# A change to a kernel

A Trainium2 kernel in raw Bass. Each change is traced through the code before it is run; then its result is given, and at the end why.

## The inputs

The reference program's inputs, by name, type and shape:

~~~text
x: float32 [3125, 16]
src: int32 [103125]
dst: int32 [103125]
edge_attr_16: float32 [103125, 16]
edge_type_8: int32 [103125]
L0_gnn_W_msg: float32 [16, 256]
L0_gnn_b_msg: float32 [256]
L0_gnn_W_attn: float32 [16, 256]
L0_gnn_b_attn: float32 [256]
L1_gnn_W1: float32 [8, 16, 16]
L1_gnn_root1: float32 [16, 16]
L1_gnn_b1: float32 [16]
L1_gnn_W2: float32 [8, 16, 16]
L1_gnn_root2: float32 [16, 16]
L1_gnn_b2: float32 [16]
~~~

## The kernel

This version passes the check below. Parts that the changes do not touch are left out, as marked.

~~~python
import concourse.bass as bass
from concourse import mybir
from contextlib import ExitStack
F32 = mybir.dt.float32
F16 = mybir.dt.float16
BF16 = mybir.dt.bfloat16
I32 = mybir.dt.int32
U8 = mybir.dt.uint8
ALU = mybir.AluOpType
ACT = mybir.ActivationFunctionType
X = mybir.AxisListType.X
NODES = 3125
EDGES = 103125
FEATS = 16
RELATIONS = 8
CHANNELS = FEATS * FEATS
EPS = 1e-5
SLOTS = 8
BLOCKS = -(-((EDGES + NODES * (SLOTS - 1)) // SLOTS) // 128)
RING = 3
BLOCKS += -BLOCKS % RING
ROWS = BLOCKS * 128
RUN = SLOTS * FEATS
ACT_PARTS = ((0, 0, FEATS), (1, 0, FEATS))
VEC_SLOTS = tuple(range(len(ACT_PARTS), SLOTS))
NP, NB = 125, 25
CUTS, CUT = 275, 375
PIECES = 6
CODED = PIECES * FEATS + 3
COLS = RING * SLOTS
CHUNK_EDGES = 128 * COLS
MORE = 1
LAST_CHUNK = (EDGES - MORE * 128) // CHUNK_EDGES
LAST_COLS = -(-((EDGES - MORE * 128) % CHUNK_EDGES + SLOTS) // 128)
ALL_EDGES = MORE * 128 + LAST_CHUNK * CHUNK_EDGES + LAST_COLS * 128
AHEAD = 2
SECOND_EARLY = 8
CODE_WORDS = -(-CODED // 2)
X_AT, IDS_AT = CODE_WORDS, CODE_WORDS + FEATS
RECORD = IDS_AT + 2
TABLE_TURNS, MATRIX_TURNS = 7, 12
TABLE_AFTER = (1, 3, 5, 6, 8, 10, 11)
LAPS = -(-BLOCKS // (TABLE_TURNS + MATRIX_TURNS))
TABLE = BLOCKS * TABLE_TURNS // (TABLE_TURNS + MATRIX_TURNS)
MATRIX = BLOCKS - TABLE
PAGES = 128 // FEATS
WITHIN = -(-NODES // PAGES)
LINES = WITHIN // 128
TAIL = WITHIN - LINES * 128
TAIL_AT = 32
assert TAIL <= TAIL_AT
ACT_LINES = (LINES - 1, LINES)
VEC_LINES = tuple(range(LINES - 1))
HELD = SLOTS * 128
CHUNKS, CHUNK = 2, HELD // 2
LOWEST = -1e37
NO_TYPE = 15.0
# ... lines 58 to 60 left out
    def __init__(self, eng, sem):
        self.eng, self.sem, self.n = eng, sem, 0
    def __call__(self, instruction):
        instruction.then_inc(self.sem, 1)
        self.n += 1
        self.eng.wait_ge(self.sem, self.n)
def at_least(eng, sem, value):
    if not isinstance(value, int) or value > 0:
        eng.wait_ge(sem, value)
def build(nc, d, out):
    ctx = ExitStack()
    with ctx:
        def sb(name, shape, dt=F32):
            return ctx.enter_context(nc.sbuf_tensor(name, shape, dt))
        in_use = []
        def sem(name):
            in_use.append(nc.alloc_semaphore(name=name))
            return in_use[-1]
        def sems(name):
            return [sem(f"{name}{u}") for u in range(RING)]
        def phase_ends():
            nc.all_engine_barrier()
            nc.clear_and_free_semaphores(in_use)
            in_use.clear()
            nc.all_engine_barrier()
        m = Tensors()
        m.row_table = nc.dram_tensor("row_table", (BLOCKS, 2 * 128), F32, kind="Internal").ap()
        m.records = nc.dram_tensor("records", (ALL_EDGES, RECORD), F32, kind="Internal").ap()
        m.row_peaks = nc.dram_tensor("row_peaks", (ROWS, CHANNELS), F32, kind="Internal").ap()
        m.row_sums = nc.dram_tensor("row_sums", (ROWS + 1, 4 * 128), F32, kind="Internal").ap()
        m.fact_table = nc.dram_tensor("fact_table", (MATRIX, 2 * HELD), F16, kind="Internal").ap()
        m.inverse_table = nc.dram_tensor("inverse_table", (MATRIX, RELATIONS, 128), F32, kind="Internal").ap()
        m.node_table = [nc.dram_tensor(f"node_table{k}", (PAGES * WITHIN, FEATS), F32, kind="Internal").ap() for k in range(2)]
        m.projected = [nc.dram_tensor(f"projected{k}", (NODES * RELATIONS, FEATS), F32, kind="Internal").ap() for k in range(2)]
        m.row_aggs = [nc.dram_tensor(f"row_aggs{k}", (ROWS, FEATS), F32, kind="Internal").ap() for k in range(2)]
# ... lines 96 to 117 left out
        m.inverse_out = nc.alloc_semaphore(name="inverse_out")
# ... lines 119 to 127 left out
        m.banks = ctx.enter_context(nc.psum_tensor("banks", [128, 8, 512], F32))
        m.psum = [m.banks[:, i, :] for i in range(8)]
        with ExitStack() as chunks:
            def chunk_sb(name, shape, dt=F32):
                return chunks.enter_context(nc.sbuf_tensor(name, shape, dt))
# ... lines 133 to 149 left out
WIDE = 112
def in_two(rows):
    return (slice(0, WIDE), slice(WIDE, rows))
def columns_of(k):
    if isinstance(k, int) and k in (0, LAST_CHUNK):
        return LAST_COLS if k else COLS + MORE
    return COLS
def chunk_at(k):
    return k * CHUNK_EDGES + (0 if isinstance(k, int) and k == 0 else MORE * 128)
def chunk_of(edge):
    return min(max(edge - MORE * 128, 0) // CHUNK_EDGES, LAST_CHUNK)
def edge_chunk(d, k):
    cols = columns_of(k)
    return d.edges[bass.ds(chunk_at(k), 128 * cols), :].rearrange("(p c) w -> p (c w)", c=cols)
def record_chunk(m, k):
    cols = columns_of(k)
    return m.records[bass.ds(chunk_at(k), 128 * cols), :].rearrange("(p c) w -> p (c w)", c=cols)
def make_rows(nc, d, m, sem):
    ctx = ExitStack()
    with ctx:
        def sb(name, shape, dt=F32):
            return ctx.enter_context(nc.sbuf_tensor(name, shape, dt))
# ... lines 172 to 175 left out
        before = sb("before", [NP, NB + 1, CUT])
# ... lines 177 to 217 left out
        heads_in, weights_in, x_in = sem("heads_in"), sem("weights_in"), sem("x_in")
# ... lines 219 to 222 left out
        CUT_GROUPS = [range(0, 4), range(4, 13), range(13, NB + 1)]
        PIECE_GROUPS = [range(0, 8), range(8, 16), range(16, 22), range(22, NB + 1)]
        MARK_GROUPS = [range(b, b + 5) for b in range(0, NB, 5)]
# ... lines 226 to 229 left out
        edges_in, first_x_in = [sem(f"first_edges_in{t}") for t in range(2)], [sem(f"first_x_in{t}") for t in range(2)]
        high_made, high_taken, mid_made, mid_taken, low_made = (sem(f"first_{x}") for x in ("high_made", "high_taken", "mid_made", "mid_taken", "low_made"))
        records_out, next_in = sem("first_records_out"), sem("next_edges_in")
# ... lines 233 to 237 left out
        with nc.Block() as block:
            def store_first(sp):
                sp.wait_ge(low_made, 1)
                sp.wait_ge(first_x_in[0], 16 * columns_of(0))
                sp.dma_start(record_chunk(m, 0), m.record[0][:, :, :].rearrange("p c w -> p (c w)")).then_inc(records_out, 16)
                sp.dma_start(m.edge_in[0][:, 0:COLS, :].rearrange("p c w -> p (c w)"), edge_chunk(d, AHEAD)).then_inc(next_in, 16)
            @block.sync
            def _(sp):
                with nc.allow_non_contiguous_dma(reason="one destination in each piece"):
                    sp.dma_start(heads_i[:, :], d.dst.rearrange("(a c) -> a c", c=CUT)[:, 0:1].rearrange("a c -> c a")).then_inc(heads_in, 16)
                for t in range(AHEAD):
                    sp.dma_start(m.edge_in[t][:, :, :].rearrange("p c w -> p (c w)"), edge_chunk(d, t)).then_inc(edges_in[t], 16)
                sp.dma_start(w_in[:, :, 0, :], d.w_attn.rearrange("k (i o) -> k i o", o=FEATS)).then_inc(weights_in, 16)
                sp.dma_start(w_in[:, :, 1, :], d.w_msg.rearrange("k (i o) -> k i o", o=FEATS)).then_inc(weights_in, 16)
                sp.dma_start(b_in[:, :, 0, :], d.b_attn.rearrange("(a i o) -> a i o", a=1, o=FEATS)).then_inc(weights_in, 16)
                sp.dma_start(b_in[:, :, 1, :], d.b_msg.rearrange("(a i o) -> a i o", a=1, o=FEATS)).then_inc(weights_in, 16)
                sp.dma_start(m.node_x[:, :, :], d.x.rearrange("(p b) f -> p b f", b=NB)).then_inc(x_in, 16)
                sp.wait_ge(parts_ready, 1)
                for row, part in enumerate((0, 1, 2, 0, 1, 0)):
# ... lines 257 to 263 left out
                sp.wait_ge(restart_out, 32)
                sp.wait_ge(records_out, 16)
                sp.wait_ge(next_in, 16)
                sp.wait_ge(low_made, AHEAD)
                sp.wait_ge(first_x_in[1], 16 * SECOND_EARLY)
                sp.wait_ge(coded_w_in, 16 * (PIECES + 3))
                sp.wait_ge(x_in, 16)
            @block.gpsimd
            def _(pool):
# ... lines 273 to 297 left out
                def fetch_x(t, columns):
                    for c in columns:
                        pool.indirect_dma_start(m.record[t][:, c, X_AT:X_AT + FEATS], None, d.x,
                                                bass.IndirectOffsetOnAxis(m.edge_in[t][:, c, FEATS:FEATS + 1], 0)).then_inc(first_x_in[t], 16)
                def take_high(t):
                    pool.wait_ge(high_made, t + 1)
                    nc.gpsimd.tensor_tensor(m.left[t][:, :, :], m.feats[t], m.coded[t][:, :, 0:FEATS], ALU.subtract).then_inc(high_taken, 1)
                def take_mid(t):
                    pool.wait_ge(mid_made, t + 1)
                    nc.gpsimd.tensor_tensor(m.left[t][:, :, :], m.left[t][:, :, :], m.coded[t][:, :, 3 * FEATS:4 * FEATS], ALU.subtract).then_inc(mid_taken, 1)
                pool.wait_ge(edges_in[0], 16)
                fetch_x(0, range(0, 3))
                for g, cuts in enumerate(CUT_GROUPS):
                    pool.wait_ge(cuts_ready, g + 1)
                    for b in cuts:
                        part = [b in pieces for pieces in PIECE_GROUPS].index(True)
                        pool.indirect_dma_start(piece[:, b, :], None, d.dst.rearrange("(a c) -> a c", c=CUT),
                                                bass.IndirectOffsetOnAxis(cut_i[:, b:b + 1], 0)).then_inc(pieces_in[part], 16)
                take_high(0)
                fetch_x(0, range(3, 14))
                take_mid(0)
                fetch_x(0, range(14, columns_of(0)))
                pool.wait_ge(edges_in[1], 16)
                take_high(1)
                fetch_x(1, range(0, 2))
# ... lines 323 to 325 left out
            def _(act):
                a = nc.scalar
                act.wait_ge(constants, 1)
                for t in range(AHEAD):
                    act.wait_ge(edges_in[t], 16)
                    a.activation(m.record_ids[t], m.edge_in[t][:, :, FEATS:], ACT.Copy)
                    a.activation(m.coded[t][:, :, 0:3 * FEATS].rearrange("p s (c f) -> p s c f", f=FEATS),
                                 m.feats[t].unsqueeze(2).broadcast_to([128, columns_of(t), 3, FEATS]), ACT.Copy).then_inc(high_made, 1)
                    act.wait_ge(high_taken, t + 1)
                    a.activation(m.coded[t][:, :, 3 * FEATS:5 * FEATS].rearrange("p s (c f) -> p s c f", f=FEATS),
                                 m.left[t][:, :, :].unsqueeze(2).broadcast_to([128, columns_of(t), 2, FEATS]), ACT.Copy).then_inc(mid_made, 1)
                    act.wait_ge(mid_taken, t + 1)
                    a.activation(m.coded[t][:, :, 5 * FEATS:6 * FEATS], m.left[t][:, :, :], ACT.Copy).then_inc(low_made, 1)
# ... lines 339 to 361 left out
            def _(dve):
# ... lines 363 to 434 left out
                v.tensor_tensor_scan(carry_t[:, 1:BLOCKS + 1], carry_t[:, 1:BLOCKS + 1], carry_t[:, 1:BLOCKS + 1], 0.0,
                                     ALU.min, ALU.min).then_inc(carry_ready, 1)
                dve.wait_ge(carry_turned, 1)
                chain(v.tensor_copy(carry[:, :], carry_ps))
# ... lines 439 to 465 left out
def attention(nc, d, m, sem, sems):
    ctx = ExitStack()
    with ctx:
        def ring(name, shape, dt=F32):
            return [ctx.enter_context(nc.sbuf_tensor(f"{name}{u}", shape, dt)) for u in range(RING)]
# ... lines 471 to 475 left out
        higher = ctx.enter_context(nc.sbuf_tensor("higher", [128, 6, FEATS, FEATS], F32))
# ... lines 477 to 481 left out
        first_peak = ctx.enter_context(nc.sbuf_tensor("first_peak", [128, CHANNELS], F32))
        prev_peak = ctx.enter_context(nc.sbuf_tensor("prev_peak", [BLOCKS, CHANNELS], F32))
        ending = ctx.enter_context(nc.sbuf_tensor("chain_ending", [BLOCKS, 2, 128], F32))
        through = ctx.enter_context(nc.sbuf_tensor("chain_through", [BLOCKS, 128], F32))
# ... lines 486 to 498 left out
        vec_made, act_made, row_peaked, peak_turned = sem("vec_made"), sem("act_made"), sem("row_peaked"), sem("peak_turned")
        halved, sums_begun = sem("halved"), sem("sums_begun")
        facts_in, peak_run, run_turned = sems("row_facts_in"), sem("peak_run"), sem("run_turned")
        run_taken, run_held, peaks_out = sem("run_taken"), sem("run_held"), sems("peaks_out")
        shifted, raised, weighed, nodes_marked, first_ready = sem("shifted"), sem("raised"), sem("weighed"), sem("nodes_marked"), sem("first_ready")
        summed, out_ready, out_stored = sem("summed"), sem("out_ready"), sems("out_stored")
        prev_cleared, first_in, prev_in, through_ready = sem("prev_cleared"), sem("first_peak_in"), sem("prev_peak_in"), sem("through_ready")
        gap_made, gap_ready, gap_raised, ending_made, ending_turned, decay_made = (sem(x) for x in ("gap_made", "gap_ready", "gap_raised", "ending_made", "ending_turned", "decay_made"))
        dve_passed = sem("dve_passed")
        edges_in, x_in = [sem(f"edges_in{t}") for t in range(2)], [sem(f"x_in{t}") for t in range(2)]
        high_made, high_taken, mid_made, mid_taken = sem("high_made"), sem("high_taken"), sem("mid_made"), sem("mid_taken")
        record_ready, records_out, sp_passed = sem("record_ready"), sem("records_out"), sem("sp_passed")
        second_x_in, second_out, fourth_edges_in = sem("second_x_in"), sem("second_out"), sem("fourth_edges_in")
        NV, NA, EARLY, BEFORE_HOLD, THREE = len(VEC_SLOTS), len(ACT_PARTS), 3, 1, 3
        def shifted_by(q, u, by):
            w = u + by
            q, u = q + w // RING, w % RING
            return q, u, q * RING + u
        def weights_of(part):
            s, low, high = part
            return m.coded_w[:, low * 2 * FEATS:high * 2 * FEATS]
        def made_at(bank, part):
            s, low, high = part
            return bank[:, 0:(high - low) * 2 * FEATS]
        def is_block(n):
            return not isinstance(n, int) or 0 <= n < BLOCKS
        def is_chunk(k):
            return not isinstance(k, int) or AHEAD <= k <= LAST_CHUNK
        LEAD, LATE = AHEAD + 1, 2
        PAIRS = (1, (LAST_CHUNK - LEAD - 1) // 2)
        PLAIN = (LAST_CHUNK - AHEAD + 1, (BLOCKS - 3) // RING)
        def steps(eng, step):
            for n in range(-RING, RING * 2 * PAIRS[0]):
                step(n // RING, n % RING, (n // RING) % 2, (n // RING + 1) // 2)
            with eng.Fori(*PAIRS) as h:
                for j in range(2):
# ... lines 535 to 543 left out
        with nc.Block() as block:
            @block.sync
            def _(sp):
                def step(q, u, j, uses):
                    qn, un, nn = shifted_by(q, u, 2)
                    p1, v1, o1 = shifted_by(q, u, -1)
                    q2, u2, n2 = shifted_by(q, u, -2)
                    if is_block(nn):
                        at_least(sp, shifted, nn - 2)
                        sp.dma_start(row_facts[un][:, :, :].rearrange("p k r -> p (k r)"),
                                     m.row_table[bass.ds(nn, 1), :].rearrange("a w -> (a w)").partition_broadcast(128)).then_inc(facts_in[un], 16)
                    if j is not None and u == 2 and is_chunk(q + AHEAD):
                        cols = columns_of(q + AHEAD)
                        full = uses if j == 0 else uses - 1
                        sp.wait_ge(x_in[j], 16 * COLS * full + 16 * cols)
                        sp.sem_inc(sp_passed, 1)
                        sp.wait_ge(record_ready, q + 1)
                        sp.dma_start(record_chunk(m, q + AHEAD), m.record[j][:, 0:cols, :].rearrange("p c w -> p (c w)")).then_inc(records_out, 16)
                        if is_chunk(q + 2 * AHEAD):
                            cols = columns_of(q + 2 * AHEAD)
                            sp.dma_start(m.edge_in[j][:, 0:cols, :].rearrange("p c w -> p (c w)"), edge_chunk(d, q + 2 * AHEAD)).then_inc(edges_in[j], 16)
                    if is_block(o1):
                        sp.wait_ge(run_taken, o1 + 1)
                        sp.dma_start(m.row_peaks[bass.ds(o1 * 128, 128), :], run[v1][:, :]).then_inc(peaks_out[v1], 16)
                    if is_block(n2):
                        sp.wait_ge(out_ready, n2 + 1)
                        sp.dma_start(m.row_sums[bass.ds(n2 * 128, 128), :], stored[u2][:, :]).then_inc(out_stored[u2], 16)
                    if isinstance(q, int) and q == 0 and u == 0:
                        sp.wait_ge(second_x_in, 16 * (COLS - SECOND_EARLY))
                        sp.dma_start(m.edge_in[1][:, :, :].rearrange("p c w -> p (c w)"), edge_chunk(d, LEAD)).then_inc(fourth_edges_in, 16)
                        sp.dma_start(record_chunk(m, 1), m.record[1][:, :, :].rearrange("p c w -> p (c w)")).then_inc(second_out, 16)
                steps(sp, step)
                for u in range(RING):
                    sp.wait_ge(out_stored[u], 16 * (BLOCKS // RING))
            @block.gpsimd
            def _(pool):
                def step(n):
                    q, u = n // RING, n % RING
                    na, ua, qa = n + 3, (n + 3) % RING, (n + 3) // RING
                    k, t, o = (n - LATE) // RING + LEAD, ((n - LATE) // RING + LEAD) % 2, (n - LATE) % RING
                    cols = columns_of(k)
                    before = (k - AHEAD) // 2
                    def fetch_x(columns):
                        if not is_chunk(k):
                            return
                        for c in columns:
                            if c < cols:
                                pool.indirect_dma_start(m.record[t][:, c, X_AT:X_AT + FEATS], None, d.x,
                                                        bass.IndirectOffsetOnAxis(m.edge_in[t][:, c, FEATS:FEATS + 1], 0)).then_inc(x_in[t], 16)
                    def fetch_runs():
                        if not is_block(na):
                            return
                        last_chunk = chunk_of(1024 * (na + 1) + SLOTS - 2)
                        if last_chunk == 1:
                            pool.wait_ge(second_out, 16)
                        at_least(pool, records_out, 16 * (last_chunk - AHEAD + 1))
                        at_least(pool, vec_made, 2 * (na - 2))
                        at_least(pool, act_made, NA * (na - 2))
                        at_least(pool, feats_turned, na - 2)
                        at_least(pool, kept, na - 2)
                        written = min(chunk_at(last_chunk + 1), ALL_EDGES)
                        pool.indirect_dma_start(runs[ua][:, :, :].rearrange("p s c -> p (s c)").bitcast(F32), None, m.records[0:written, :],
                                                bass.IndirectOffsetOnAxis(m.facts[:, na, 0:1], 0)).then_inc(runs_in[ua], 16)
                    if n < 0:
                        fetch_runs()
                    if n == -1:
                        for c in range(SECOND_EARLY, COLS):
                            pool.indirect_dma_start(m.record[1][:, c, X_AT:X_AT + FEATS], None, d.x,
                                                    bass.IndirectOffsetOnAxis(m.edge_in[1][:, c, FEATS:FEATS + 1], 0)).then_inc(second_x_in, 16)
                    if k == LEAD and o == 0:
                        pool.wait_ge(fourth_edges_in, 16)
                        pool.wait_ge(second_out, 16)
                    if is_chunk(k) and o == 0:
                        at_least(pool, edges_in[t], 16 * before)
                        at_least(pool, records_out, 16 * (k - 2 * AHEAD + 1))
                    fetch_x(range(o * SLOTS, o * SLOTS + SLOTS))
                    if n >= 0:
                        fetch_runs()
                nc.gpsimd.memset(prev_peak[:, :], 0.0).then_inc(prev_cleared, 1)
                for n in range(-RING, BLOCKS):
                    step(n)
                pool.wait_ge(prev_cleared, 1)
                for u in range(RING):
                    pool.wait_ge(peaks_out[u], 16 * (BLOCKS // RING))
                pool.indirect_dma_start(first_peak[:, :], None, m.row_peaks, bass.IndirectOffsetOnAxis(m.first_end[:, 0:1], 0)).then_inc(first_in, 16)
                last_rows = m.row_peaks.rearrange("(p r) c -> p r c", r=128)
                pool.dma_start(prev_peak[1:1 + WIDE, :], last_rows[0:WIDE, 127, :]).then_inc(prev_in, 16)
                pool.dma_start(prev_peak[1 + WIDE:BLOCKS, :], last_rows[WIDE:BLOCKS - 1, 127, :]).then_inc(prev_in, 16)
            @block.scalar
            def _(act):
                a = nc.scalar
                def step(q, u, j, uses):
# ... lines 636 to 654 left out
                    def chunk_low():
                        if j is None or u != 0 or not is_chunk(q + AHEAD):
                            return
                        cols = columns_of(q + AHEAD)
                        act.wait_ge(mid_taken, q + 1)
                        a.activation(m.coded[j][:, 0:cols, 5 * FEATS:6 * FEATS], m.left[j][:, 0:cols, :], ACT.Copy).then_inc(record_ready, 1)
                    def chunk_high():
                        if j is None or u != 1 or not is_chunk(q + LEAD):
                            return
                        t, cols = 1 - j, columns_of(q + LEAD)
                        if isinstance(q, int) and q == 0:
                            act.wait_ge(fourth_edges_in, 16)
                            act.wait_ge(second_out, 16)
                        at_least(act, edges_in[t], 16 * uses)
                        at_least(act, records_out, 16 * q)
                        a.activation(m.record_ids[t][:, 0:cols, :], m.edge_in[t][:, 0:cols, FEATS:], ACT.Copy)
                        a.activation(m.coded[t][:, 0:cols, 0:3 * FEATS].rearrange("p s (c f) -> p s c f", f=FEATS),
                                     m.feats[t][:, 0:cols, :].unsqueeze(2).broadcast_to([128, cols, 3, FEATS]), ACT.Copy).then_inc(high_made, 1)
                    def chunk_mid():
                        if j is None or u != 2 or not is_chunk(q + LEAD):
                            return
                        t, cols = 1 - j, columns_of(q + LEAD)
                        act.wait_ge(high_taken, q + 2)
                        a.activation(m.coded[t][:, 0:cols, 3 * FEATS:5 * FEATS].rearrange("p s (c f) -> p s c f", f=FEATS),
                                     m.left[t][:, 0:cols, :].unsqueeze(2).broadcast_to([128, cols, 2, FEATS]), ACT.Copy).then_inc(mid_made, 1)
                    if is_block(o1):
                        act.wait_ge(shifted, o1 + 1)
# ... lines 682 to 684 left out
                    if is_block(na):
                        at_least(act, picked, na - 2)
                        a.activation(free[ua][:, :], m.facts[:, bass.ds(na, 1), 2:1 + SLOTS].rearrange("p a s -> p (a s)"), ACT.Copy).then_inc(free_ready, 1)
                    if is_block(n1):
                        act.wait_ge(feats_turned, n1 + 1)
# ... lines 690 to 699 left out
                    if is_block(n):
                        act.wait_ge(run_turned, n + 1)
                        at_least(act, run_held, n - 2)
                        at_least(act, peaks_out[u], 16 * q)
                        a.activation(run[u][:, :], back_ps, ACT.Copy, scale=m.is_end[:, bass.ds(n, 1)]).then_inc(run_taken, 1)
                    if is_block(n):
                        act.wait_ge(nodes_marked, n + 1)
                        at_least(act, summed, n - 2)
                        a.activation(same_first[u][:, :], same[u][:, :], ACT.Copy, scale=m.lead[:, bass.ds(n, 1)]).then_inc(first_ready, 1)
                    if is_block(n2):
                        act.wait_ge(picked, n2 + 1)
                        a.activation(m.edge_ids[:, bass.ds(n2, 1), :, :].rearrange("p a s c -> p (a s) c"), ids[u2], ACT.Copy).then_inc(kept, 1)
                    times_source(NA - 1)
                    chunk_low()
# ... lines 714 to 719 left out
            def _(pe):
                t = nc.tensor
                def step(q, u, j, uses):
                    q1, u1, n1 = shifted_by(q, u, 1)
                    p1, v1, o1 = shifted_by(q, u, -1)
# ... lines 725 to 742 left out
                    def weigh_for_act(i):
                        if not is_block(n1):
                            return
                        pe.wait_ge(feats_ready, n1 + 1)
                        at_least(pe, act_made, NA * n1 + i)
                        t.matmul(made_at(act_ps, ACT_PARTS[i]), turned[u1][:, ACT_PARTS[i][0], :], weights_of(ACT_PARTS[i]), start=True, stop=True).then_inc(act_weights, 1)
                    def weigh_for_vec(b, v, h):
                        if not is_block(b):
                            return
                        pe.wait_ge(feats_ready, b + 1)
                        at_least(pe, vec_made, 2 * b + h)
                        for i in range(THREE):
                            last = t.matmul(vec_ps[:, i, :], turned[v][:, VEC_SLOTS[h * THREE + i], :], m.coded_w[:, :], start=True, stop=True)
                        last.then_inc(vec_weights, 1)
# ... lines 757 to 794 left out
            def _(dve):
                v = nc.vector
                def step(q, u, j, uses):
                    q1, u1, n1 = shifted_by(q, u, 1)
                    q2, u2, n2 = shifted_by(q, u, 2)
                    p1, v1, o1 = shifted_by(q, u, -1)
                    n = q * RING + u
                    def weigh(h):
                        if not is_block(o1):
                            return
                        half = slice(h * (SLOTS // 2), (h + 1) * (SLOTS // 2))
                        dve.wait_ge(raised, 2 * o1 + h + 1)
                        v.tensor_tensor(pair[v1][:, half, :, 1, :], pair[v1][:, half, :, 1, :], pair[v1][:, half, :, 0, :], ALU.mult).then_inc(weighed, 1)
                    def times_source(b, v_, h):
                        if not is_block(b):
                            return
                        if h == 0:
                            dve.wait_ge(picked, b + 1)
                            at_least(dve, summed, b - 2)
                        dve.wait_ge(vec_weights, 2 * b + h + 1)
                        slots = slice(VEC_SLOTS[h * THREE], VEC_SLOTS[h * THREE] + THREE)
                        v.tensor_tensor(pair[v_][:, slots, :, :, :].rearrange("p s i c o -> p s i (c o)"),
                                        vec_ps.rearrange("p s (i n) -> p s i n", i=FEATS),
                                        sources[v_][:, slots, :].unsqueeze(3).broadcast_to([128, THREE, FEATS, 2 * FEATS]),
                                        ALU.mult).then_inc(vec_made, 1)
                    times_source(n, u, 1)
                    if is_block(n2):
# ... lines 822 to 824 left out
                        v.copy_predicated(runs[u2][:, 1:SLOTS, :], free[u2][:, :].unsqueeze(2).broadcast_to([128, SLOTS - 1, RECORD]),
                                          runs[u2][:, 0:1, :].broadcast_to([128, SLOTS - 1, RECORD])).then_inc(picked, 1)
                    if is_block(n):
                        dve.wait_ge(vec_made, 2 * (n + 1))
# ... lines 829 to 833 left out
                        at_least(dve, summed, n - 2)
                        v.tensor_tensor(same[u][:, :], row_facts[u][:, 1, :], m.own_end[:, bass.ds(n, 1)].broadcast_to([128, 128]), ALU.is_equal).then_inc(nodes_marked, 1)
                        dve.wait_ge(halved, 2 * n + 1)
                        v.tensor_tensor(higher[:, 4:6, :, :], higher[:, 0:2, :, :], higher[:, 2:4, :, :], ALU.max).then_inc(halved, 1)
                        dve.wait_ge(halved, 2 * n + 2)
                        v.tensor_tensor(row_peak[u][:, :].rearrange("p (i o) -> p i o", o=FEATS), higher[:, 4, :, :], higher[:, 5, :, :], ALU.max).then_inc(row_peaked, 1)
                    if j is not None and u == 2 and is_chunk(q + LEAD):
                        t, cols = 1 - j, columns_of(q + LEAD)
                        dve.wait_ge(high_made, q + 2)
                        v.tensor_tensor(m.left[t][:, 0:cols, :], m.feats[t][:, 0:cols, :], m.coded[t][:, 0:cols, 0:FEATS], ALU.subtract).then_inc(high_taken, 1)
                    if j is not None and u == 0 and is_chunk(q + AHEAD):
                        t, cols = j, columns_of(q + AHEAD)
                        dve.wait_ge(mid_made, q + 1)
                        v.tensor_tensor(m.left[t][:, 0:cols, :], m.left[t][:, 0:cols, :], m.coded[t][:, 0:cols, 3 * FEATS:4 * FEATS], ALU.subtract).then_inc(mid_taken, 1)
                    weigh(0)
                    if is_block(n):
# ... lines 850 to 854 left out
                        for h in range(2):
                            v.tensor_tensor_scan(m.peak[u][:, h, 1:129], row_facts[u][:, 0, :], peak_t_ps[:, h, :],
                                                 before[:, h, 128:129], ALU.add, ALU.max).then_inc(peak_run, 1)
                    weigh(1)
                    times_source(n1, u1, 0)
# ... lines 860 to 864 left out
                keep = m.keep[:, 0:128]
                v.tensor_tensor_scan(through[:, :], keep, keep, 1.0, ALU.mult, ALU.min).then_inc(through_ready, 1)
                dve.wait_ge(first_in, 16)
                dve.wait_ge(prev_in, 32)
                v.tensor_tensor(m.decay[:, :], prev_peak[:, :], first_peak[0:BLOCKS, :], ALU.subtract).then_inc(gap_made, 1)
                dve.wait_ge(gap_made, 1)
                v.tensor_scalar(m.decay[:, :], m.decay[:, :], 0.0, None, ALU.min).then_inc(gap_ready, 1)
                dve.wait_ge(gap_raised, 1)
                dve.wait_ge(through_ready, 1)
# ... lines 874 to 892 left out
class Projection:
    BATCHES = [range(b, min(b + 4, NB)) for b in range(0, NB, 4)]
    def __init__(self, nc, d, m, sem, k, ctx, x, x_final, batch_final):
        def sb(name, shape, dt=F32):
            return ctx.enter_context(nc.sbuf_tensor(f"{name}{k}", shape, dt))
# ... lines 898 to 915 left out
    def clear(self, pool):
        nc = self.nc
        nc.gpsimd.memset(self.no_node[:, :], 0.0).then_inc(self.cleared, 1)
        nc.gpsimd.memset(self.tail[:, :, :], 0.0).then_inc(self.cleared, 1)
        nc.gpsimd.memset(self.weights[:, :], 0.0).then_inc(self.cleared, 1)
        nc.gpsimd.memset(self.x_t[:, :, :], 1.0).then_inc(self.cleared, 1)
    def load_weights(self, sp):
        m, weights = self.m, self.weights
        weights_in, root_in, bias_in = self.d.layers[self.k]
        sp.wait_ge(self.cleared, 4)
        sp.dma_start(m.node_table[self.k][NODES:, :].rearrange("(a n) f -> a (n f)", a=1), self.no_node[:, :]).then_inc(self.x_out, 16)
        sp.dma_start(m.stacked_w[:, :], weights_in.rearrange("r i o -> (r i) o")).then_inc(self.w_in, 16)
        sp.dma_start(weights[0:FEATS, 0:RELATIONS * FEATS].rearrange("i (r o) -> i r o", r=RELATIONS), weights_in.rearrange("r i o -> i r o")).then_inc(self.w_in, 16)
        sp.dma_start(weights[0:FEATS, RELATIONS * FEATS:], root_in).then_inc(self.w_in, 16)
        sp.dma_start(weights[FEATS:FEATS + 1, RELATIONS * FEATS:], bias_in.rearrange("(a n) -> a n", a=1)).then_inc(self.w_in, 16)
# ... lines 931 to 956 left out
        def turn(j):
            pe.wait_ge(self.x_final, self.batch_final(j))
            at_least(pe, self.x_ready, j - 1)
            for i, b in enumerate(self.BATCHES[j]):
                last = t.transpose(self.turned_ps[j % 2][:, i * NP:(i + 1) * NP], self.x[:, b, :], self.m.ident[0:NP, 0:NP])
            last.then_inc(self.x_turned, 1)
# ... lines 963 to 977 left out
        def turned(j):
            act.wait_ge(self.x_turned, j + 1)
            at = slice(self.BATCHES[j][0], self.BATCHES[j][-1] + 1)
            a.activation(self.x_t[0:FEATS, at, :], self.turned_ps[j % 2][:, 0:len(self.BATCHES[j]) * NP].rearrange("f (b n) -> f b n", n=NP), ACT.Copy).then_inc(self.x_ready, 1)
# ... lines 982 to 999 left out
        for whole, left, high, mid, low in ((paged[:, :, :, :], rest[:, :, :, :], *parts), (tail[:, :, :], tail[:, :, :], x_tail, tail_mid[:, :, :], tail_low[:, :, :])):
# ... lines 1001 to 1008 left out
def middle(nc, d, m, sem):
    ctx = ExitStack()
    with ctx:
        def sb(name, shape, dt=F32):
            return ctx.enter_context(nc.sbuf_tensor(name, shape, dt))
        GROUP = 5
        PARTS = NB // GROUP
# ... lines 1016 to 1044 left out
        after = sb("count_after", [BLOCKS, RELATIONS, 128])
# ... lines 1046 to 1061 left out
        HALF = SLOTS // 2
        ROUND = 12582912.0
# ... lines 1064 to 1074 left out
        def part(c):
            return slice(c * GROUP, (c + 1) * GROUP)
        with nc.Block() as block:
            @block.gpsimd
            def _(pool):
                g = nc.gpsimd
                first_rows = first_sums_all[:, :, :].rearrange("p k c -> p (k c)")
                pool.indirect_dma_start(first_rows, None, m.row_sums[0:ROWS, :], bass.IndirectOffsetOnAxis(m.first_end[:, 0:1], 0)).then_inc(firsts_in, 16)
                project.clear(pool)
                g.iota(line_i[:, :], pattern=[[128, LINES]], base=0, channel_multiplier=1).then_inc(numbers_ready, 1)
# ... lines 1085 to 1087 left out
                pool.wait_ge(ends_in, 32)
                pool.indirect_dma_start(m.row_sums, bass.IndirectOffsetOnAxis(m.first_end_out[:, 0:1], 0), first_rows, None).then_inc(firsts_out, 16)
                pool.wait_ge(firsts_out, 16)
                for b in range(NB):
                    pool.indirect_dma_start(rows_all[:, b, :, :].rearrange("p c n -> p (c n)"), None, m.row_sums[0:ROWS, :],
                                            bass.IndirectOffsetOnAxis(m.node_last[:, b:b + 1], 0)).then_inc(rows_in[b // GROUP], 16)
            @block.tensor
            def _(pe):
# ... lines 1096 to 1159 left out
            def _(sp):
                for part in in_two(BLOCKS):
                    sp.dma_start(end_sums[part, :, :].rearrange("p k c -> p (k c)"), m.row_sums[0:ROWS, :].rearrange("(p r) c -> p r c", r=128)[part, 127, :]).then_inc(ends_in, 16)
                sp.wait_ge(facts_back, 6)
                sp.dma_start(m.fact_table, facts_t[:, :]).then_inc(facts_out, 16)
                project.load_weights(sp)
                sp.wait_ge(whole_ready, 1)
                sp.dma_start(m.inverse_table.rearrange("n r x -> n (r x)"), after[TABLE:BLOCKS, :, :].rearrange("n r x -> n (r x)")).then_inc(m.inverse_out, 16)
                project.store_and_page(sp)
                sp.wait_ge(facts_out, 16)
# ... lines 1170 to 1253 left out
def layer_end(nc, d, m, sem, k, out):
    ctx = ExitStack()
    with ctx:
        def sb(name, shape, dt=F32):
            return ctx.enter_context(nc.sbuf_tensor(f"{name}_{k}", shape, dt))
        def sem_k(name):
            return sem(f"{name}_{k}")
# ... lines 1261 to 1277 left out
        BATCHES = Projection.BATCHES if k == 0 else [range(0, 16), range(16, NB)]
# ... lines 1279 to 1286 left out
            def _(pool):
                if k == 0:
                    project.clear(pool)
                pool.wait_ge(sums_out, 32)
                for j, batch in enumerate(BATCHES):
                    for b in batch:
                        pool.indirect_dma_start(agg_all[:, b, :], None, m.row_aggs[k], bass.IndirectOffsetOnAxis(m.node_last[:, b:b + 1], 0)).then_inc(aggs_in[j], 16)
            @block.tensor
            def _(pe):
                t = nc.tensor
                for f in range(FEATS):
                    t.transpose(turned_ps[f], m.messages[:, f, :], m.ident[:, :]).then_inc(turned, 1)
                pe.wait_ge(ends_ready, 1)
                for i in range(2):
                    last = t.transpose(ends_ps[i], both[:, i, :], m.ident[0:BLOCKS, 0:BLOCKS])
                last.then_inc(ends_turned, 1)
                pe.wait_ge(carry_ready, 1)
                t.transpose(carry_ps, carry_t[:, 0:BLOCKS], m.ident[0:FEATS, 0:FEATS]).then_inc(carry_turned, 1)
                if k == 0:
                    project.products_of(pe)
# ... lines 1307 to 1377 left out
def gather_messages(nc, m, sem, sems, k):
    ctx = ExitStack()
    PAIR, DEEP = 2, 4
    with ctx:
        def ring(name, shape, dt=F32, n=PAIR):
            return [ctx.enter_context(nc.sbuf_tensor(f"{name}{k}_{u}", shape, dt)) for u in range(n)]
        def sem_k(name):
            return sem(f"{name}{k}")
# ... lines 1386 to 1405 left out
        def counted(lap, i):
            lap, i = lap + i // MATRIX_TURNS, i % MATRIX_TURNS
            return lap * MATRIX_TURNS + i, lap * MATRIX_TURNS + i, i % PAIR, lap * (MATRIX_TURNS // PAIR) + i // PAIR
        def deep(lap, i):
            lap, i = lap + i // MATRIX_TURNS, i % MATRIX_TURNS
            return i % DEEP, lap * (MATRIX_TURNS // DEEP) + i // DEEP, lap
        def is_one(w, of=MATRIX):
            return not isinstance(w, int) or 0 <= w < of
        def laps(eng, lap):
            lap(0)
            with eng.Fori(1, LAPS - 1) as q:
                lap(q)
            lap(LAPS - 1)
        with nc.Block() as block:
            @block.gpsimd
            def _(pool):
                for n in range(TABLE):
                    i = n % TABLE_TURNS
                    at_least(pool, reduced, n - TABLE_TURNS + 1)
                    for s in range(SLOTS):
                        pool.indirect_dma_start(got[i][:, s, :], None, m.projected[k], bass.IndirectOffsetOnAxis(m.message_at[:, n, s:s + 1], 0)).then_inc(got_in[i], 16)
            @block.sync
            def _(sp):
                sp.wait_ge(m.inverse_out, 16)
                for w in range(MATRIX):
                    at_least(sp, rows_ready, w - DEEP + 1)
                    sp.dma_start(facts[w % DEEP][:, :], m.fact_table[w, :].partition_broadcast(128)).then_inc(facts_in[w % DEEP], 16)
                    lap = w // MATRIX_TURNS if w < PAIR else w // MATRIX_TURNS + 1
                    if k == 0 and (w == 0 or w % MATRIX_TURNS == PAIR) and lap < LAPS:
                        blocks = slice(lap * MATRIX_TURNS, min((lap + 1) * MATRIX_TURNS, MATRIX))
                        for r in range(RELATIONS):
                            sp.dma_start(m.inverse[r * FEATS:(r + 1) * FEATS, blocks, :],
                                         m.inverse_table[blocks, r, :].partition_broadcast(FEATS)).then_inc(m.inverse_in, 16)
# ... lines 1439 to 1445 left out
                    def pick(c):
                        if is_one(w):
                            if c == 0:
                                pe.wait_ge(hot_ready, w + 1)
                                pe.wait_ge(act_hot_ready, w + 1)
                            at_least(pe, pages_kept, CHUNKS * (w - PAIR) + c + 1)
                            at = slice(c * CHUNK, (c + 1) * CHUNK)
                            for line in range(LINES):
                                for part in range(3):
                                    t.matmul(picked_ps[u][c][:, :], m.x_parts[:, part, line, :], hot[u][:, line, at], start=(line == 0 and part == 0), stop=False)
                            t.matmul(picked_ps[u][c][:, :], m.x_tail[:, :], hot[u][0:3 * TAIL_AT, LINES, at], start=False, stop=True).then_inc(picks_made, 1)
# ... lines 1457 to 1486 left out
                def step(q, i):
                    make_hot(q, i + 1)
                    w2, n2, u2, uses2 = counted(q, i - 2)
                    if is_one(w2):
                        act.wait_ge(made, w2 + 1)
                        nc.scalar.activation(m.messages[:, :, bass.ds(n2 + TABLE, 1)].rearrange("p f a -> p (f a)"), made_ps, ACT.Copy).then_inc(kept, 1)
# ... lines 1493 to 1499 left out
                def make_hot(q, i):
                    w, n, u, uses = counted(q, i)
                    if not is_one(w):
                        return
                    u4, uses4, lap = deep(q, i)
                    dve.wait_ge(facts_in[u4], 16 * (uses4 + 1))
                    at_least(dve, picks_made, CHUNKS * (w - PAIR + 1))
                    for line in VEC_LINES:
                        last = v.tensor_scalar(hot[u][:, line, :], within[u4], m.line_no[:, line:line + 1], None, ALU.is_equal)
                    last.then_inc(hot_ready, 1)
                def weigh_got(q, i):
                    w = TABLE_TURNS * q + i
                    if is_one(w, TABLE):
                        dve.wait_ge(got_in[i], 16 * SLOTS * (q + 1))
                        norm = m.norm[:, bass.ds(w, 1), :].rearrange("p a s -> p (a s)").unsqueeze(2).broadcast_to([128, SLOTS, FEATS])
                        v.tensor_tensor(got[i][:, :, :], got[i][:, :, :], norm, ALU.mult).then_inc(weighted, 1)
                def sum_got(q, i):
                    w = TABLE_TURNS * q + i
                    if is_one(w, TABLE):
                        dve.wait_ge(weighted, w + 1)
                        v.tensor_reduce(m.messages[:, :, bass.ds(w, 1)].rearrange("p f a -> p (f a)"), got[i][:, :, :].rearrange("p s f -> p f s"), X, ALU.add).then_inc(reduced, 1)
                def keep_page(q, i, c):
                    w, n, u, uses = counted(q, i)
                    u4, uses4, lap = deep(q, i)
                    if not is_one(w):
                        return
                    part = slice(c * CHUNK, (c + 1) * CHUNK)
                    at_least(dve, spread_made, CHUNKS * (w - PAIR) + c + 1)
                    dve.wait_ge(picks_made, CHUNKS * w + c + 1)
                    v.scalar_tensor_tensor(paged[u][:, part], kinds[u4][0][:, part], m.group_no[:, :], picked_ps[u][c][:, :],
                                           ALU.is_equal, ALU.mult).then_inc(pages_kept, 1)
                def keep_type(q, i, c):
                    w, n, u, uses = counted(q, i)
                    u4, uses4, lap = deep(q, i)
                    if not is_one(w):
                        return
                    part = slice(c * CHUNK, (c + 1) * CHUNK)
                    if c == 0:
                        at_least(dve, rows_ready, w - PAIR + 1)
                    dve.wait_ge(spread_made, CHUNKS * w + c + 1)
                    v.scalar_tensor_tensor(typed[u][:, part], kinds[u4][1][:, part], m.group_no[:, :], spread_ps[c][:, :],
                                           ALU.is_equal, ALU.mult).then_inc(typed_ready, 1)
                def sum_rows(q, i):
                    w, n, u, uses = counted(q, i)
                    if not is_one(w):
                        return
                    dve.wait_ge(typed_ready, CHUNKS * (w + 1))
                    at_least(dve, scaled_ready, w - PAIR + 1)
                    v.tensor_reduce(rows[u][:, :], typed[u][:, :].rearrange("p (r s) -> p r s", s=SLOTS), X, ALU.add).then_inc(rows_ready, 1)
                def scale_rows(q, i):
                    w, n, u, uses = counted(q, i)
                    u4, uses4, lap = deep(q, i)
                    if not is_one(w):
                        return
                    dve.wait_ge(rows_ready, w + 1)
                    at_least(dve, made, w - PAIR + 1)
                    if k == 0:
                        dve.wait_ge(m.inverse_in, 16 * RELATIONS * (lap + 1))
                    v.tensor_tensor(scaled[u][:, :], rows[u][:, :], m.inverse[:, bass.ds(w, 1), :].rearrange("p a x -> p (a x)"), ALU.mult).then_inc(scaled_ready, 1)
# ... lines 1559 to 1574 left out
def kernel(x, src, dst, edge_attr_16, edge_type_8, L0_gnn_W_msg, L0_gnn_b_msg, L0_gnn_W_attn, L0_gnn_b_attn,
# ... lines 1576 to 1590 left out
    given = {name[3:]: nc.dram_tensor(name, a.shape, mybir.dt.from_np(a.dtype), kind="ExternalInput").ap() for name, a in arrays.items()}
# ... lines 1592 to 1595 left out
    out = nc.dram_tensor("out", (NODES, FEATS), F32, kind="ExternalOutput").ap()
# ... lines 1597 to 1599 left out
~~~

## The check

Each version is built for the chip and then run in the instruction-level simulator with its race detector on. The run must end, and the outputs must be finite and agree with the reference within bounds. A version can fail by a data race, a semaphore race, a deadlock, NaN or inf, wrong values, a read of memory that it has not written, or a refusal by the build. The simulator fills memory that was never written with NaN and refuses most reads of bytes that still belong to an earlier tile. The race detector takes semaphore waits and drains, with what follows from them, as order. Queue order serves between TensorE's matmuls and transposes, except in the row-tile case below; on another engine it does not order a compute instruction's write after an earlier compute instruction's read, whatever the distance. It also counts as data races, when nothing orders them, two engines on one PSUM bank and 32-partition quadrant, reads included; two matmuls from different row tiles of one tiling mode into one bank and quadrant; and two Pool instructions in which different Q7 cores both read or both write the same 16 partitions, the cores being counted from each operand's start partition. A wait on an engine's compute instruction covers its earlier compute instructions. Most reads of SBUF or PSUM bytes last written under another tensor's name are refused, padding included.

## Change 1, to the kernel above

~~~diff
--- before.py
+++ after.py
@@ -505,7 +505,8 @@
         prev_cleared, first_in, prev_in, through_ready = sem("prev_cleared"), sem("first_peak_in"), sem("prev_peak_in"), sem("through_ready")
         gap_made, gap_ready, gap_raised, ending_made, ending_turned, decay_made = (sem(x) for x in ("gap_made", "gap_ready", "gap_raised", "ending_made", "ending_turned", "decay_made"))
         dve_passed = sem("dve_passed")
-        edges_in, x_in = [sem(f"edges_in{t}") for t in range(2)], [sem(f"x_in{t}") for t in range(2)]
+        THIRDS = COLS // SLOTS
+        edges_in, x_in = [sem(f"edges_in{t}") for t in range(2)], [[sem(f"x_in{t}_{o}_") for o in range(THIRDS)] for t in range(2)]
         high_made, high_taken, mid_made, mid_taken = sem("high_made"), sem("high_taken"), sem("mid_made"), sem("mid_taken")
         record_ready, records_out, sp_passed = sem("record_ready"), sem("records_out"), sem("sp_passed")
         second_x_in, second_out, fourth_edges_in = sem("second_x_in"), sem("second_out"), sem("fourth_edges_in")
@@ -522,6 +523,8 @@
             return bank[:, 0:(high - low) * 2 * FEATS]
         def is_block(n):
             return not isinstance(n, int) or 0 <= n < BLOCKS
+        def thirds_out(k):
+            return THIRDS * (k - AHEAD) + -(-columns_of(k) // SLOTS) if k >= AHEAD else 0
         def is_chunk(k):
             return not isinstance(k, int) or AHEAD <= k <= LAST_CHUNK
         LEAD, LATE = AHEAD + 1, 2
@@ -552,13 +555,21 @@
                         at_least(sp, shifted, nn - 2)
                         sp.dma_start(row_facts[un][:, :, :].rearrange("p k r -> p (k r)"),
                                      m.row_table[bass.ds(nn, 1), :].rearrange("a w -> (a w)").partition_broadcast(128)).then_inc(facts_in[un], 16)
-                    if j is not None and u == 2 and is_chunk(q + AHEAD):
+                    def store_third(o):
                         cols = columns_of(q + AHEAD)
                         full = uses if j == 0 else uses - 1
-                        sp.wait_ge(x_in[j], 16 * COLS * full + 16 * cols)
-                        sp.sem_inc(sp_passed, 1)
-                        sp.wait_ge(record_ready, q + 1)
-                        sp.dma_start(record_chunk(m, q + AHEAD), m.record[j][:, 0:cols, :].rearrange("p c w -> p (c w)")).then_inc(records_out, 16)
+                        low, high = o * SLOTS, min((o + 1) * SLOTS, cols)
+                        if low >= high:
+                            return
+                        sp.wait_ge(x_in[j][o], 16 * SLOTS * full + 16 * (high - low))
+                        if o == 0:
+                            sp.sem_inc(sp_passed, 1)
+                            sp.wait_ge(record_ready, q + 1)
+                        sp.dma_start(record_chunk(m, q + AHEAD)[:, low * RECORD:high * RECORD], m.record[j][:, low:high, :].rearrange("p c w -> p (c w)")).then_inc(records_out, 16)
+                    if j is not None and u == 1 and is_chunk(q + AHEAD):
+                        store_third(0)
+                    if j is not None and u == 2 and is_chunk(q + AHEAD):
+                        store_third(2)
                         if is_chunk(q + 2 * AHEAD):
                             cols = columns_of(q + 2 * AHEAD)
                             sp.dma_start(m.edge_in[j][:, 0:cols, :].rearrange("p c w -> p (c w)"), edge_chunk(d, q + 2 * AHEAD)).then_inc(edges_in[j], 16)
@@ -568,6 +579,8 @@
                     if is_block(n2):
                         sp.wait_ge(out_ready, n2 + 1)
                         sp.dma_start(m.row_sums[bass.ds(n2 * 128, 128), :], stored[u2][:, :]).then_inc(out_stored[u2], 16)
+                    if j is not None and u == 1 and is_chunk(q + AHEAD):
+                        store_third(1)
                     if isinstance(q, int) and q == 0 and u == 0:
                         sp.wait_ge(second_x_in, 16 * (COLS - SECOND_EARLY))
                         sp.dma_start(m.edge_in[1][:, :, :].rearrange("p c w -> p (c w)"), edge_chunk(d, LEAD)).then_inc(fourth_edges_in, 16)
@@ -589,14 +602,14 @@
                         for c in columns:
                             if c < cols:
                                 pool.indirect_dma_start(m.record[t][:, c, X_AT:X_AT + FEATS], None, d.x,
-                                                        bass.IndirectOffsetOnAxis(m.edge_in[t][:, c, FEATS:FEATS + 1], 0)).then_inc(x_in[t], 16)
+                                                        bass.IndirectOffsetOnAxis(m.edge_in[t][:, c, FEATS:FEATS + 1], 0)).then_inc(x_in[t][o], 16)
                     def fetch_runs():
                         if not is_block(na):
                             return
                         last_chunk = chunk_of(1024 * (na + 1) + SLOTS - 2)
                         if last_chunk == 1:
                             pool.wait_ge(second_out, 16)
-                        at_least(pool, records_out, 16 * (last_chunk - AHEAD + 1))
+                        at_least(pool, records_out, 16 * thirds_out(last_chunk))
                         at_least(pool, vec_made, 2 * (na - 2))
                         at_least(pool, act_made, NA * (na - 2))
                         at_least(pool, feats_turned, na - 2)
@@ -615,7 +628,7 @@
                         pool.wait_ge(second_out, 16)
                     if is_chunk(k) and o == 0:
                         at_least(pool, edges_in[t], 16 * before)
-                        at_least(pool, records_out, 16 * (k - 2 * AHEAD + 1))
+                        at_least(pool, records_out, 16 * thirds_out(k - AHEAD))
                     fetch_x(range(o * SLOTS, o * SLOTS + SLOTS))
                     if n >= 0:
                         fetch_runs()
@@ -666,7 +679,7 @@
                             act.wait_ge(fourth_edges_in, 16)
                             act.wait_ge(second_out, 16)
                         at_least(act, edges_in[t], 16 * uses)
-                        at_least(act, records_out, 16 * q)
+                        at_least(act, records_out, 16 * THIRDS * q)
                         a.activation(m.record_ids[t][:, 0:cols, :], m.edge_in[t][:, 0:cols, FEATS:], ACT.Copy)
                         a.activation(m.coded[t][:, 0:cols, 0:3 * FEATS].rearrange("p s (c f) -> p s c f", f=FEATS),
                                      m.feats[t][:, 0:cols, :].unsqueeze(2).broadcast_to([128, cols, 3, FEATS]), ACT.Copy).then_inc(high_made, 1)
~~~

### Trace

1. Hunks in order.
- Hunk 1: `THIRDS = 24 // 8 = 3`. `x_in` becomes 2×3 semaphores, four more than before.
- Hunk 2: adds `thirds_out(k)`.
- Hunk 3: the store of `m.record[j]` to `m.records` is split into `store_third(o)`. Third 0 goes at u == 1 and third 2 at u == 2. It touches `x_in[j][o]`, `sp_passed`, `record_ready` and `records_out`.
- Hunk 4: `store_third(1)` at the end of u == 1.
- Hunk 5: Pool's `fetch_x` increments `x_in[t][o]`. `fetch_runs` waits for `16 * thirds_out(last_chunk)` on `records_out`.
- Hunk 6: Pool at o == 0 waits for `16 * thirds_out(k - AHEAD)`.
- Hunk 7: ACT's `chunk_high` waits for `16 * THIRDS * q`.

2. Constants. CHUNK_EDGES = 3072. LAST_CHUNK = 102997 // 3072 = 33, remainder 1621. LAST_COLS = ceil(1629/128) = 13. thirds_out(2) = 3, thirds_out(3) = 6, thirds_out(33) = 93 + 2 = 95. It is called only in Pool's Python loop, so `k >= AHEAD` gets integers. Semaphore names such as `x_in0_0_` are distinct. Four more semaphores is small against the 256 on the core, of which some are reserved.

3. `x_in` counts. Pool step n has k = (n−2)//3 + 3 and o = (n−2)%3.
- Chunk 2: n = −3 (o=1), n = −2 (o=2), and o=0 would be n = −4, which the loop does not have.
- Recomputing: (−3−2)//3 = −2 gives k = 1, o = 1. n = −1 gives k = 2, o = 0. So chunk 2 is fetched at n = −1, 0, 1, chunk 3 at n = 2, 3, 4, and chunk k, third o, at n = 3(k−3)+2+o. The line before was wrong.
- SP q = 0 (j=0, uses=0, full=0) waits `x_in[0][o] >= 128`, eight gathers. q = 1 (j=1, uses=1, full=0) waits 128. q = 2 (uses=1, full=1) waits 256.
- q = 31, chunk 33, full = 15: third 0 waits 1920+128, third 1 waits 1920+80, third 2 is skipped since low 16 ≥ high 13. The counts match the gathers. The tail of `steps` is left out.
- Can a later gather fill an earlier wait? Chunk k+2 on `x_in[t][o]` follows Pool's `records_out >= 16*thirds_out(k)`, which needs all three stores of chunk k issued if the count is honest. Step 6 tests that.

4. Deadlock? In SP terms chunk q+2, third o, is fetched at Pool step n = 3q−1+o.
- `store_third(0)` at SP step 3q+1 needs Pool step 3q−1 and `record_ready >= q+1`, from ACT's `chunk_low` at step 3q. That needs DVE's `mid_taken` at step 3q, earlier than any SP work of step 3q+1.
- `store_third(1)` needs Pool step 3q, and third 2 needs Pool step 3q+1 as the old store did.
- Pool's o == 0 wait at n = 3q−1 needs chunk q, stored by SP step 3(q−2)+2.
- ACT at step 3q+1 needs 48q, chunk q+1, stored by SP step 3q−1.
No wait points forward, so no cycle appears. `sp_passed` now rises one step earlier, with the same count. No printed line waits on it.

5. Reload of `m.edge_in[j]` at u == 2. The gathers reading its index columns are now covered by three waits on SP, `x_in[j][0]`, `[1]` at u == 1 and `[2]` just before. ACT's reads are covered by `record_ready`. All sit earlier on SP's own stream, so the overwrite is ordered. The stores' source `m.record[j][:, low:high, :]` is covered by `x_in[j][o]` for the x columns and `record_ready` for the coded columns. The DRAM slices `[low*RECORD:high*RECORD]` are disjoint.

6. `records_out` as a shared counter. The Trainium skill's page "DMA: Bandwidth & Descriptors" states that completion is not FIFO per issuing engine, and that with two DMAs in flight on one semaphore a wait can pass on the later DMA's increments. So each wait value must be one that only the intended stores can reach.
- Before the change, the store of chunk q+2 followed `record_ready >= q+1`. That follows `chunk_high` at ACT step 3(q−1)+1, which waited `16*(q−1)`, so chunk q was complete. Chunk q+1 is not covered by that chain.
- The other old chain: the wait on all of `x_in[j]` included the gathers of Pool step 3q+1. These follow `fetch_runs` of Pool step 3q (na = 3q+3), with last_chunk = chunk_of(1024(3q+4)+6) = (3072(q+1)+902)//3072 = q+1. So Pool had waited for chunk q+1's store before SP could issue chunk q+2's. One store was in flight at a time.

7. The same chain after the change. `store_third(0)` of chunk q+2 waits only for the gathers of Pool step 3q−1. These follow `fetch_runs` of step 3q−2 (na = 3q+1): chunk_of(1024(3q+2)+6) = (3072q+1926)//3072 = q. `fetch_runs` of step 3q−1 gives (3072(q+1)−122)//3072 = q too. So chunk q+1 is not waited for on that path.
- Take q = 1. SP step 2 issues third 2 of chunk 2, the third increment (32→48). SP step 4 issues third 0 of chunk 3 (48→64).
- Waiters at 48: Pool `fetch_runs` at step 3 (last_chunk 2) and ACT `chunk_high` at step 4.
- Is SP's step-4 store ordered after either wait? Before it SP waits on `shifted >= 4` (nn = 6), `x_in[1][0]` (Pool step 2), `record_ready >= 2` (ACT step 3), and at step 3 `run_taken >= 3`, `out_ready >= 2`.
- `shifted >= 4` concerns block 3, whose runs were fetched at Pool step 0. Pool step 3 fetches block 6, which nothing above needs. ACT step 4 comes after `record_ready` 2. The lines that increment `shifted` are left out, but ACT waits `shifted >= o1+1`, which ties the count to the block number.
- So no printed wait places the fourth store after 48 was reached by the first three. Two thirds of chunk 2, plus partial increments from chunk 2's last third and chunk 3's first, can reach 48. The wait can be met by different increments.

8. Consequence. With the count filled early, `fetch_runs` reads `m.records[0:written, :]` and Pool step 5 overwrites `m.record[0]` while third 2 may be landing. That data race follows from the ambiguous wait and comes no earlier than it. `store_third(1)` waits on Pool step 3q gathers, issued before that step's `fetch_runs`, so it too is unordered with the wait at 48q. Only third 2 keeps the old chain.

9. Weighing. Counts, slices and the last chunk agree, and no deadlock or illegal operand shows. The fault is on `records_out` at value 48, first at q = 1: the increment from chunk 3's first third is not ordered with the waits of Pool step 3 and ACT step 4. The lack of order holds on every schedule, while stale data needs unlucky timing. The forecast is a semaphore race, with a data race second.

Verdict before the run: it fails with a semaphore race (chance of passing: 14 in 100).

### Result

The version failed with a semaphore race.

~~~text
SemaphoreRace: SP (I-671) increments semaphore 161:records_out from 48 to 64 and is not ordered after Pool (I-1365)'s wait for it >= 48, which can be met by SP (I-650) (incremented it to 32), SP (I-654) (incremented it to 48) and also by SP (I-654) (incremented it to 48) and this update: on hardware the wait may pass after either.
~~~

## Trying a fix

Steps 7 and 9 found it: I-671 is chunk 3's `store_third(0)`, 48 to 64; I-650 and I-654 are chunk 2's second and third increments; I-1365 is likely the `fetch_runs` wait. SP must see `48 * q` before chunk q+2's first store, covering Pool and ACT waits alike.

~~~diff
--- before.py
+++ after.py
@@ -566,4 +566,5 @@
                             sp.sem_inc(sp_passed, 1)
                             sp.wait_ge(record_ready, q + 1)
+                            at_least(sp, records_out, 16 * THIRDS * q)
                         sp.dma_start(record_chunk(m, q + AHEAD)[:, low * RECORD:high * RECORD], m.record[j][:, low:high, :].rearrange("p c w -> p (c w)")).then_inc(records_out, 16)
                     if j is not None and u == 1 and is_chunk(q + AHEAD):
~~~

Each chunk's stores now start after all earlier chunks' increments, and Pool and ACT wait only at chunk totals, so no later increment can fill those waits. The new wait needs only stores issued earlier on SP, so it adds no cycle. The main risk is a wait on the earlier `sp_passed` in the lines left out, or another race that the first one hid. Neither shows in the printed lines, so a pass is likely. Chance of passing: 82 in 100.

The patched version passed the check.

The run confirms that the race is gone and that the new SP wait brings no deadlock; the patched version was not run on a chip. The patch cures the fault. The cause's "SP must see `48 * q`" is too strong: separate completion semaphores per buffer and third, with matching waits, are another repair. The patch gives up overlap between consecutive chunks' stores, and holds SP's later DMAs until the earlier stores land.

## Why change 1 failed

The deciding rule is in the Trainium skill, "DMA: Bandwidth & Descriptors": DMAs in flight on one semaphore can fill each other's count.

In the original kernel the single store of a full chunk waited for all 24 gathers. The last eight follow Pool's wait for the previous chunk's store, so one store was in flight at a time.

A chip could be harmed: `fetch_runs` could gather rows of `m.records` not yet landed (not run).

The trace in hindsight. Step 7 decided it, with step 6's chain; the numbers recount.

Step 3 opened with "Chunk 2: n = −3 (o=1), n = −2 (o=2)". Chunk 2 is fetched at n = −1, 0, 1, as its next line corrected.

Step 8's "Pool step 5 overwrites `m.record[0]` while third 2 may be landing" names the wrong third. Step 5 (k = 4, o = 0) writes columns 0–7, read by third 0; columns 16–23 are rewritten at step 7. No data race was reported in the patched version.

Step 6's "One store was in flight at a time" is shown only for full chunks. Chunk 33 has 13 columns and so no gathers at Pool step 94 (3q+1 at q = 31); the printed lines do not show what ordered its store in the original kernel.

Step 7's list of the waiters at 48 is incomplete: Pool also waits for 48 in `fetch_runs` at steps 4 and 5, and at step 5 before the gathers of chunk 4. The message does not say which of Pool's waits I-1365 is; the cause is the same for each.

Step 7 inferred the meaning of `shifted` from ACT's wait on it, since the lines that increment it are left out; the message settles that nothing orders the fourth store after Pool's wait. Steps 3 and 4 left open the tail of `steps` and whether any left-out line waits on `sp_passed`; the patched version passed with the left-out lines as they were.

To carry over. When one DMA is split into parts with earlier, narrower waits, check for each wait on its completion semaphore that no part it does not count can be issued before the counted parts have brought it to that value. Rescaling the wait values is not enough where the old single wait was what kept one DMA in flight.
